# Rescheduling the transformer block's phase boundaries: maxima spread, next-batch projections moved earlier, and the MLP entry, output projection and first layernorm split into halves

A Trainium2 kernel in raw Bass, reviewed for correctness before it was run.

## The reference

~~~python
import numpy as np
import jax
import jax.numpy as jnp
def _softmax(x, axis=-1):
    return jax.nn.softmax(x, axis=axis)
def _gelu(x):
    return jax.nn.gelu(x, approximate=True)
def _silu(x):
    return jax.nn.silu(x)
def _sigmoid(x):
    return jax.nn.sigmoid(x)
def _layernorm(x, axis=-1, eps=1e-05):
    m = jnp.mean(x, axis=axis, keepdims=True)
    v = jnp.var(x, axis=axis, keepdims=True)
    return (x - m) / jnp.sqrt(v + eps)
def _scatter_add(tgt, idx, src, axis=0):
    return tgt.at[idx].add(src)
def _segment_sum(src, seg, n):
    return jax.ops.segment_sum(src, seg, n)
kernel_name = 'mk_seq_postln_d1_jaxref_r4_5eac0b'
def setup_inputs(seed: int=0):
    np.random.seed(seed)
    _w = jnp.asarray
    def _L0_attn_setup():
        import jax, jax.numpy as jnp
        import numpy as np
        D_MODEL = 256
        NUM_HEADS = 16
        D_K = 256
        D_V = 256
        D_IN = 256
        THETA = 10000.0
        B, S = (2, 512)
        def _rope(t, theta):
            hd = t.shape[-1]
            inv_freq = 1.0 / theta ** (jnp.arange(0, hd, 2, dtype=jnp.float32) / hd)
            pos = jnp.arange(t.shape[-2], dtype=jnp.float32)
            ang = pos[:, None] * inv_freq[None, :]
            cos, sin = (jnp.cos(ang), jnp.sin(ang))
            tp = t.reshape(t.shape[:-1] + (hd // 2, 2))
            t0, t1 = (tp[..., 0], tp[..., 1])
            out = jnp.stack([t0 * cos - t1 * sin, t0 * sin + t1 * cos], axis=-1)
            return out.reshape(t.shape)
        key = jax.random.key(seed)
        k1, k2, k3, k4, k5 = jax.random.split(key, 5)
        std_qkv = (2.0 / (D_IN + D_K)) ** 0.5
        std_o = (2.0 / (D_V + D_MODEL)) ** 0.5
        x = jax.random.normal(k1, (B, S, D_IN), jnp.float32)
        wq = jax.random.normal(k2, (D_IN, D_K), jnp.float32) * std_qkv
        wk = jax.random.normal(k3, (D_IN, D_K), jnp.float32) * std_qkv
        wv = jax.random.normal(k4, (D_IN, D_V), jnp.float32) * std_qkv
        wo = jax.random.normal(k5, (D_V, D_MODEL), jnp.float32) * std_o
        return {'x': x, 'wq': wq, 'wk': wk, 'wv': wv, 'wo': wo}
    _L0_attn_in = _L0_attn_setup()
    def _L0_ffn_setup():
        import jax, jax.numpy as jnp
        import numpy as np
        import math
        D_IN = 256
        FEATURES = (1024, 1024, 256)
        BATCH, SEQ = (8, 512)
        def _conn_dense(kernel_bool, x):
            w = jnp.where(kernel_bool, jnp.float32(1.0), jnp.float32(-1.0))
            return x @ w
        key = jax.random.key(seed)
        kx, kk0, kk1, kk2 = jax.random.split(key, 4)
        x = jax.random.normal(kx, (BATCH, SEQ, D_IN), dtype=jnp.float32)
        k0 = jax.random.randint(kk0, (2 * D_IN, FEATURES[0]), 0, 2).astype(jnp.bool_)
        k1 = jax.random.randint(kk1, (FEATURES[0], FEATURES[1]), 0, 2).astype(jnp.bool_)
        k2 = jax.random.randint(kk2, (FEATURES[1], FEATURES[2]), 0, 2).astype(jnp.bool_)
        s0 = jnp.asarray(1.0 / math.sqrt(2 * D_IN), dtype=jnp.float32)
        s1 = jnp.asarray(1.0 / math.sqrt(FEATURES[0]), dtype=jnp.float32)
        s2 = jnp.asarray(1.0 / math.sqrt(FEATURES[1]), dtype=jnp.float32)
        return {'x': x, 'k0': k0, 'k1': k1, 'k2': k2, 's0': s0, 's1': s1, 's2': s2}
    _L0_ffn_in = _L0_ffn_setup()
    _d = {'L0_attn_x': _L0_attn_in['x'], 'L0_attn_wq': _L0_attn_in['wq'], 'L0_attn_wk': _L0_attn_in['wk'], 'L0_attn_wv': _L0_attn_in['wv'], 'L0_attn_wo': _L0_attn_in['wo'], 'L0_ffn_k0': _L0_ffn_in['k0'], 'L0_ffn_k1': _L0_ffn_in['k1'], 'L0_ffn_k2': _L0_ffn_in['k2'], 'L0_ffn_s0': _L0_ffn_in['s0'], 'L0_ffn_s1': _L0_ffn_in['s1'], 'L0_ffn_s2': _L0_ffn_in['s2']}
    _x0 = _d['L0_attn_x']
    _d['L0_attn_x'] = jax.random.normal(jax.random.fold_in(jax.random.key(seed), 1), (8, 1024, 256), dtype=_x0.dtype)
    del _x0
    return _d
def reference(L0_attn_x, L0_attn_wq, L0_attn_wk, L0_attn_wv, L0_attn_wo, L0_ffn_k0, L0_ffn_k1, L0_ffn_k2, L0_ffn_s0, L0_ffn_s1, L0_ffn_s2):
    def _L0_attn_ref(x, wq, wk, wv, wo):
        import jax, jax.numpy as jnp
        import numpy as np
        D_MODEL = 256
        NUM_HEADS = 16
        D_K = 256
        D_V = 256
        D_IN = 256
        THETA = 10000.0
        B, S = (2, 512)
        def _rope(t, theta):
            hd = t.shape[-1]
            inv_freq = 1.0 / theta ** (jnp.arange(0, hd, 2, dtype=jnp.float32) / hd)
            pos = jnp.arange(t.shape[-2], dtype=jnp.float32)
            ang = pos[:, None] * inv_freq[None, :]
            cos, sin = (jnp.cos(ang), jnp.sin(ang))
            tp = t.reshape(t.shape[:-1] + (hd // 2, 2))
            t0, t1 = (tp[..., 0], tp[..., 1])
            out = jnp.stack([t0 * cos - t1 * sin, t0 * sin + t1 * cos], axis=-1)
            return out.reshape(t.shape)
        b, s, _ = x.shape
        hd = D_K // NUM_HEADS
        hdv = D_V // NUM_HEADS
        q = jnp.einsum('bsd,de->bse', x, wq).reshape(b, s, NUM_HEADS, hd).transpose(2, 0, 1, 3)
        k = jnp.einsum('bsd,de->bse', x, wk).reshape(b, s, NUM_HEADS, hd).transpose(2, 0, 1, 3)
        v = jnp.einsum('bsd,de->bse', x, wv).reshape(b, s, NUM_HEADS, hdv).transpose(2, 0, 1, 3)
        q = _rope(q, THETA)
        k = _rope(k, THETA)
        scale = 1.0 / jnp.sqrt(jnp.asarray(hd, jnp.float32))
        scores = jnp.einsum('hbqd,hbkd->hbqk', q, k) * scale
        causal = jnp.tril(jnp.ones((s, s), dtype=bool))
        scores = jnp.where(causal, scores, -jnp.inf)
        attn = jax.nn.softmax(scores, axis=-1)
        o = jnp.einsum('hbqk,hbkd->hbqd', attn, v)
        o = o.transpose(1, 2, 0, 3).reshape(b, s, D_V)
        return jnp.einsum('bsd,de->bse', o, wo)
    def _L0_ffn_ref(x, k0, k1, k2, s0, s1, s2):
        import jax, jax.numpy as jnp
        import numpy as np
        import math
        D_IN = 256
        FEATURES = (1024, 1024, 256)
        BATCH, SEQ = (8, 512)
        def _conn_dense(kernel_bool, x):
            w = jnp.where(kernel_bool, jnp.float32(1.0), jnp.float32(-1.0))
            return x @ w
        h = jnp.concatenate([x, -x], axis=-1)
        h = s0 * _conn_dense(k0, h)
        h = jax.nn.relu(h) * 2
        h = s1 * _conn_dense(k1, h)
        h = jax.nn.relu(h) * 2
        h = s2 * _conn_dense(k2, h)
        return h
    x = L0_attn_x
    x = _layernorm(x + _L0_attn_ref(x, L0_attn_wq, L0_attn_wk, L0_attn_wv, L0_attn_wo), axis=-1)
    x = _layernorm(x + _L0_ffn_ref(x, L0_ffn_k0, L0_ffn_k1, L0_ffn_k2, L0_ffn_s0, L0_ffn_s1, L0_ffn_s2), axis=-1)
    return x
_drawn_inputs = setup_inputs
def setup_inputs(seed=0):
    import zlib
    import numpy as np
    out = dict(_drawn_inputs(seed))
    spreads = {}
    factors = {}
    for name, (base, spread) in spreads.items():
        noise = np.random.default_rng([zlib.crc32(name.encode()), seed]).standard_normal(out[name].shape)
        drawn = base * np.exp(spread * noise) if base else spread * noise
        out[name] = jnp.asarray(drawn.astype(out[name].dtype))
    for name, factor in factors.items():
        out[name] = (out[name] * factor).astype(out[name].dtype)
    return out
~~~

## The kernel before

This version passed the check below.

Parts that the change does not touch are left out, as marked.

~~~python
from contextlib import ExitStack
import concourse.bass as bass
from concourse import mybir
import numpy as np
F32, BF16, F16, U8 = mybir.dt.float32, mybir.dt.bfloat16, mybir.dt.float16, mybir.dt.uint8
ALU, ACT, AX = mybir.AluOpType, mybir.ActivationFunctionType, mybir.AxisListType
P = 128
B, S, D = 8, 1024, 256
H, HD = 16, 16
T = S // P
F = 1024
HG = 4
G = H // HG
NC = D // P
BANK = 512
EPS = 1e-5
LOWEST = -3.0e38
SCALE = float(HD) ** -0.5
Q_PARTS = (0, 1, 2, 0, 1, 0)
K_PARTS = (0, 0, 0, 1, 1, 2)
KR = HD * len(Q_PARTS)
KM = KR + 3
W1_SCALE = 1.0 / 16
OUT_FACTOR = 2.0 * 2.0 * 2.0 / W1_SCALE
ST_UNITS = (
    ((0, 0, 512, 0),),
    ((0, 512, 1024, 0),),
    ((1, 128, 512, 0), (7, 896, 1024, 384)),
    ((2, 256, 512, 0), (6, 768, 1024, 256)),
    ((3, 384, 512, 0), (5, 640, 1024, 128)),
    ((4, 512, 1024, 0),),
    ((1, 512, 1024, 0),),
    ((2, 512, 1024, 0),),
    ((3, 512, 1024, 0),),
)
NU = len(ST_UNITS)
DIAG = tuple(tuple(c for k, a, b, c in u if a == k * P) for u in ST_UNITS)
MASKED = tuple(u for u in range(NU) if DIAG[u])
MX_UNITS = (
    ((7, 0, 512, 0),),
    ((7, 512, 1024, 0),),
    ((6, 0, 512, 0),),
    ((6, 512, 896, 0), (0, 0, 128, 384)),
    ((5, 0, 512, 0),),
    ((5, 512, 768, 0), (1, 0, 256, 256)),
    ((4, 0, 512, 0),),
    ((3, 0, 512, 0),),
    ((2, 0, 384, 0), (4, 512, 640, 384)),
)
NMX = len(MX_UNITS)
MX_STEPS = HG * NMX + 1
ROPE_BESIDE = (3, 3, 3, 3, 2, 0, 0, 0)
MX_BESIDE = ((0, 0, 0, 0, 0, 4, 4, 4, 1, 1, 1, 1), (5, 5, 5, 5, 5, 5, 5, 5, 1, 1, 1, 1))
MX_MLP = sum(map(sum, MX_BESIDE))
MX_AT = tuple(min(4, max(0, G * MX_STEPS - MX_MLP - 4 * i)) for i in range(G * NU))
assert MX_MLP + sum(MX_AT) == G * MX_STEPS and not any(MX_AT[-NU:])
STACK_OF = (0, 1, 2, 0)
V_ROW = HD + 1
LAG = 2
RING = 3
def st_ring():
    uses = []
    for g in range(G):
        for u in range(NU):
            uses += [("st", g, u, 0), ("st", g, u, 1)]
            if u == 3 and g > 0:
                uses.append(("ot", g - 1, 0, 0))
    uses.append(("ot", G - 1, 0, 0))
    return uses
ST_RING = st_ring()
SLOT = {use: i for i, use in enumerate(ST_RING)}
def take(steps, n):
    if steps is not None:
        for _ in range(n):
            next(steps, None)
def spread(n, i, of):
    return n * (i + 1) // of - n * i // of
def first(b):
    return isinstance(b, int) and b == 0
def build(nc, x, wq, wk, wv, wo, k0, k1, k2, s0, s1, s2, cos, sin, ident, tri, out, scratch):
    with ExitStack() as ctx:
        def sb(name, shape, dt):
            return ctx.enter_context(nc.sbuf_tensor(name, shape, dt))
        def sem(name):
            return ctx.enter_context(nc.semaphore(name))
        psum = ctx.enter_context(nc.psum_tensor("psum", [P, 8, BANK], F32))
        w_qkv = sb("w_qkv", [P, NC, 3, D], F32)
        w_o = sb("w_o", [P, NC, D], F32)
        w0 = sb("w0", [P, NC, F], F16)
        w1 = sb("w1", [P, F // P, F], F16)
        w2 = sb("w2", [P, F // P, D], F16)
# ... lines 92 to 180 left out
        NMASK = len(MASKED)
        MXB = G * MX_STEPS
# ... lines 183 to 186 left out
        def _(sp):
# ... lines 188 to 229 left out
            def load_x(nxt):
                sp.wait_ge(x_kept, nxt)
                sp.sem_inc(sp_passed, 1)
                sp.wait_ge(xt_mm, nxt * 2)
                sp.sem_inc(sp_passed, 1)
                sp.dma_start(x_in[:, :, :], x[nxt].rearrange("(t p) d -> p t d", p=P)).then_inc(x_loaded, 16)
            def store_out(f, c):
                sp.wait_ge(out_done, f * 8 + 4 * (c + 1))
                sp.sem_inc(sp_passed, 1)
                sp.dma_start(out[f, c * BANK:(c + 1) * BANK, :].rearrange("(t p) d -> p t d", p=P), y[:, :, :])\
                    .then_inc(out_stored, 16)
            def one(b, f, last=False):
                stack(b, 0)
                stack(b, 1)
# ... lines 244 to 270 left out
        def _(pe):
            def turn(dst, src):
                return pe.matmul(dst, src, id_sb[:, :], start=True, stop=True, is_transpose=True,
                                 skip_group_check=True)
            def turn_x(b, h):
                if h == 0:
                    pe.wait_ge(x_loaded, b * 16 + 16)
# ... lines 278 to 281 left out
                for c in range(NC):
                    for t in range(4):
                        mm = turn(psum[:, 4 + c, t * P:(t + 1) * P], x_in[:, 4 * h + t, c * P:(c + 1) * P])
                mm.then_inc(xt_mm, 1)
            def project_v(b, h):
                if h:
# ... lines 288 to 292 left out
                for t in range(4 * h, 4 * h + 4):
                    for c in range(NC):
                        mm = pe.matmul(psum[:, t // 2 - 2 * h, (t % 2) * D:(t % 2 + 1) * D],
                                       x_t[:, c, t * P:(t + 1) * P], w_qkv[:, c, 0, :],
                                       start=(c == 0), stop=(c == NC - 1), skip_group_check=True)
                mm.then_inc(v_mm, 1)
            def project_qk(b, n, h):
                bank = 6 if n == 3 else 4
                if h == 0:
                    if n == 0:
                        pe.wait_ge(xt_copied, b * 2 + 2)
                    elif n == 1:
                        pe.wait_ge(cos_done, b * 4 + 1)
                    elif first(b):
                        pe.wait_ge(cos_done, 2)
                    else:
                        pe.wait_ge(res_done, b * T - (4 if n == 2 else 0))
                for c in range(NC):
                    mm = pe.matmul(psum[:, bank + h, :],
                                   w_qkv[:, c, 1 + n % 2, (n // 2) * P:(n // 2 + 1) * P],
                                   x_t[:, c, h * BANK:(h + 1) * BANK],
                                   start=(c == 0), stop=(c == NC - 1), skip_group_check=True)
                if h:
                    mm.then_inc(qk_mm, 1)
            def turn_x1(f):
                pe.wait_ge(at_copied, f * 2 + 2)
                pe.wait_ge(x1_done, f * T + T)
                for h in range(2):
                    for c in range(NC):
                        for t in range(4):
                            mm = turn(psum[:, 2 * h + c, t * P:(t + 1) * P], x1[:, 4 * h + t, c * P:(c + 1) * P])
                    mm.then_inc(x1t_mm, 1)
            def mlp(f, k, steps=None):
                n = 0
                def bank():
                    nonlocal n
                    if n < 4:
                        if k == 0:
                            pe.wait_ge(x1_lo_done, f * 2 + 2)
                        else:
                            pe.wait_ge(y_done, f * 8 + n + 1)
                    elif n < 20:
                        pe.wait_ge(h_lo, f * 32 + 16 * k + n - 3)
                    n += 1
                    return (n - 1) % 4
                for o in range(F // P):
                    q = bank()
                    for c in range(NC):
                        for a in (x1_hi, x1_lo):
                            mm = pe.matmul(psum[:, q, :], w0[:, c, o * P:(o + 1) * P],
                                           a[:, c, k * BANK:(k + 1) * BANK],
                                           start=(c == 0 and a is x1_hi), stop=(c == NC - 1 and a is x1_lo),
                                           skip_group_check=True)
                    mm.then_inc(ff_mm, 1)
                pe.wait_ge(h_lo, f * 32 + 16 * k + 8)
                for o in range(F // P):
                    q = bank()
                    for c in range(F // P):
                        for i, a in enumerate(h1):
                            mm = pe.matmul(psum[:, q, :], w1[:, c, o * P:(o + 1) * P], a[:, c, :],
                                           start=(c == 0 and i == 0), stop=(c == 7 and i == 1),
                                           skip_group_check=True)
                        if c == 7:
                            mm.then_inc(ff_mm, 1)
                        take(steps, spread(MX_BESIDE[k][o], c, 8))
                pe.wait_ge(h_lo, f * 32 + 16 * k + 16)
                for t in range(4):
                    q = bank()
                    for c in range(F // P):
                        for i, a in enumerate(h2):
                            mm = pe.matmul(psum[:, q, 0:D], a[:, c, t * P:(t + 1) * P], w2[:, c, :],
                                           start=(c == 0 and i == 0), stop=(c == 7 and i == 1),
                                           skip_group_check=True)
                        if c == 7:
                            mm.then_inc(ff_mm, 1)
                        take(steps, spread(MX_BESIDE[k][8 + t], c, 8))
            def maxima(b):
                for e in range(MXB):
                    g, n = divmod(e, MX_STEPS)
                    j, u = divmod(n, NMX)
                    buf = STACK_OF[g]
                    if n == 0:
                        pe.wait_ge(stacked[buf], stacked_value(b, g))
                    if n == MX_STEPS - 1:
                        pe.wait_ge(m_found, b * 4 + g + 1)
                        turn(psum[:, 4 + e % 2, 0:P], m_col[:, :]).then_inc(mx_mm, 1)
                        yield
                        continue
                    if e == 0:
                        pe.wait_ge(cos_done, b * 4 + 3)
                    elif e >= 2:
                        pe.wait_ge(mx_read, b * MXB + e - 1)
                    for t, a, end, col in MX_UNITS[u]:
                        mm = pe.matmul(psum[:, 4 + e % 2, col:col + end - a],
                                       q_st[0:KR, buf, j, t * P:(t + 1) * P], k_st[0:KR, buf, j, a:end],
                                       start=True, stop=True, skip_group_check=True)
                    mm.then_inc(mx_mm, 1)
                    yield
            def ring_wait(b, f, use):
                i = SLOT[use]
                if i < 2:
                    if f is not None:
                        pe.wait_ge(y_done, f * 8 + 8)
                    else:
                        pe.wait_ge(v_copied, 2)
# ... lines 398 to 404 left out
            def scores_t(b, f, g, u, h):
# ... lines 406 to 408 left out
                for i in range(2):
                    for t, a, e, col in ST_UNITS[u]:
                        mm = pe.matmul(psum[:, q + i, col:col + e - a],
                                       k_st[0:KM, STACK_OF[g], 2 * h + i, t * P:(t + 1) * P],
                                       q_st[0:KM, STACK_OF[g], 2 * h + i, a:e],
                                       start=True, stop=True, skip_group_check=True)
                mm.then_inc(st_mm, 1)
            def times_v(b, g, u):
                if u == 0:
# ... lines 418 to 421 left out
                pe.wait_ge(exp_done, b * 72 + 18 * g + 2 * u + 2)
                if u in MASKED:
                    pe.wait_ge(mask_done, b * 4 * NMASK + NMASK * g + MASKED.index(u) + 1)
                for t, a, e, col in ST_UNITS[u]:
                    bank, first = a // BANK, a - a // BANK * BANK
                    for j in range(HG):
                        mm = pe.matmul(psum[32 * j:32 * j + 32, 6 + bank, first:first + e - a],
                                       v_all[:, t, (HG * g + j) * V_ROW:(HG * g + j) * V_ROW + 32],
                                       probs[:, (NU * g + u) % RING, j, col:col + e - a],
                                       start=(t == 0), stop=(u == NU - 1 or (bank == 0 and u == 4)),
                                       skip_group_check=True)
                mm.then_inc(pv_done, 1)
            def turn_o(b, f, g):
                pe.wait_ge(o_copied, b * 4 + g + 1)
                q = ring_wait(b, f, ("ot", g, 0, 0))
                for t in range(T):
                    mm = turn(psum[:, q + t // 4, (t % 4) * P:(t % 4 + 1) * P], o_t[:, t * P:(t + 1) * P])
                mm.then_inc(ot_mm, 1)
            def attention(b, f, steps, last):
                for g in range(G):
                    for u in range(NU):
                        n = MX_AT[NU * g + u]
                        scores_t(b, f, g, u, 0)
                        take(steps, spread(n, 0, 3))
                        scores_t(b, f, g, u, 1)
                        take(steps, spread(n, 1, 3))
                        if u == 3 and g > 0:
                            turn_o(b, f, g - 1)
                        if u >= LAG:
                            times_v(b, g, u - LAG)
                        elif g > 0:
                            times_v(b, g - 1, NU - LAG + u)
                        take(steps, spread(n, 2, 3))
                        if g == G - 1 and not last:
                            if u < 2:
                                turn_x(b + 1, u)
                            elif u < 4:
                                project_qk(b + 1, 0, u - 2)
                            elif u in (6, 7):
                                project_qk(b + 1, 1, u - 6)
                for u in range(NU - LAG, NU):
                    times_v(b, G - 1, u)
            def out_project(b, f, last):
                if not last:
                    project_v(b + 1, 0)
                turn_o(b, f, G - 1)
                if not last:
                    project_v(b + 1, 1)
                pe.wait_ge(normed, b * 4 + 4)
                for c in range(NC):
                    if c == 1 and not last:
                        pe.wait_ge(v_copied, (b + 1) * 2 + 2)
                    elif c == 1:
                        pe.wait_ge(exp_done, b * 72 + 72)
                    for t in range(T):
                        mm = turn(psum[:, 2 - 2 * c + t // 4, (t % 4) * P:(t % 4 + 1) * P],
                                  attn[:, t, c * P:(c + 1) * P])
                    mm.then_inc(at_mm, 1)
                pe.wait_ge(at_copied, b * 2 + 2)
                if not last:
                    pe.wait_ge(cos_done, (b + 1) * 4 + 2)
                pe.wait_ge(mx_read, b * MXB + MXB)
                pe.wait_ge(o_copied, b * 4 + 4)
                for t in range(T):
                    for c in range(NC):
                        mm = pe.matmul(psum[:, 4 + t // 2, (t % 2) * D:(t % 2 + 1) * D],
                                       attn_t[:, c, t * P:(t + 1) * P], w_o[:, c, :],
                                       start=(c == 0), stop=(c == NC - 1), skip_group_check=True)
                    mm.then_inc(wo_mm, 1)
            def one(b, f, last=False):
                for n in (2, 3):
                    project_qk(b, n, 0)
                    project_qk(b, n, 1)
                steps = maxima(b)
                if f is not None:
                    turn_x1(f)
                    mlp(f, 0, steps)
                    mlp(f, 1, steps)
                else:
                    take(steps, MX_MLP)
                attention(b, f, steps, last)
                out_project(b, f, last)
            pe.wait_ge(consts_in, 16 * 11)
            pe.wait_ge(ready, 1)
            turn_x(0, 0)
            turn_x(0, 1)
            for n in range(2):
                project_qk(0, n, 0)
# ... lines 510 to 520 left out
        def _(act):
            def copy_xt(b, h):
                act.wait_ge(xt_mm, b * 2 + h + 1)
                act.activation(x_t[:, :, h * BANK:(h + 1) * BANK], psum[:, 4:6, :], ACT.Copy).then_inc(xt_copied, 1)
            def copy_v(b, h):
                act.wait_ge(v_mm, b * 2 + h + 1)
                act.activation(v_ones[:, 4 * h:4 * h + 4, :, 0:HD],
                               psum[:, 0:2, :].rearrange("p b (t h d) -> p (b t) h d", t=2, d=HD),
                               ACT.Copy).then_inc(v_copied, 1)
            def turn_x1(f):
                for h in range(2):
                    act.wait_ge(x1t_mm, f * 2 + h + 1)
                    act.activation(x1_hi[:, :, h * BANK:(h + 1) * BANK], psum[:, 2 * h:2 * h + 2, :], ACT.Copy)\
                        .then_inc(x1_hi_done, 1)
            def mlp(f, k):
                for n in range(16):
                    act.wait_ge(ff_mm, f * 40 + 20 * k + n + 1)
                    h = (h1 if n < 8 else h2)[0]
                    act.activation(h[:, n % 8, :], psum[:, n % 4, :], ACT.Relu).then_inc(h_hi, 1)
            def exps(b, g, u, h):
                act.wait_ge(st_mm, b * 72 + 18 * g + 2 * u + h + 1)
                U = NU * g + u
                if U >= RING and h == 0:
                    act.wait_ge(pv_done, b * 36 + U - RING + 1)
                q = 2 * (SLOT[("st", g, u, h)] % 2)
                act.activation(probs[:, U % RING, 2 * h:2 * h + 2, :], psum[:, q:q + 2, :], ACT.Exp,
                               scale=SCALE).then_inc(exp_done, 1)
            def copy_o(b, g):
                act.wait_ge(pv_done, b * 36 + NU * (g + 1))
                if g > 0:
                    act.wait_ge(ot_mm, b * 4 + g)
                act.activation(o_t[:, :], psum[:, 6:8, :], ACT.Copy).then_inc(o_copied, 1)
            def attention(b, last):
                for g in range(G):
                    for u in range(NU):
                        exps(b, g, u, 0)
                        if u == LAG and g > 0:
                            copy_o(b, g - 1)
                        exps(b, g, u, 1)
                        if g == G - 1 and u < 2 and not last:
                            copy_xt(b + 1, u)
                copy_o(b, G - 1)
                if not last:
                    copy_v(b + 1, 0)
                    copy_v(b + 1, 1)
                for c in range(NC):
                    act.wait_ge(at_mm, b * 2 + c + 1)
                    act.activation(attn_t[:, c, :], psum[:, 2 - 2 * c:4 - 2 * c, :], ACT.Copy).then_inc(at_copied, 1)
            def one(b, f, last=False):
                if f is not None:
                    turn_x1(f)
                    mlp(f, 0)
                    mlp(f, 1)
                attention(b, last)
            act.wait_ge(pool_ready, 1)
            act.wait_ge(ready, 2)
            for h in range(2):
                copy_xt(0, h)
            for h in range(2):
                copy_v(0, h)
            one(0, None)
            with act.Fori(0, B - 2) as i:
                one(i + 1, i)
            one(B - 1, B - 2, last=True)
            turn_x1(B - 1)
            mlp(B - 1, 0)
            mlp(B - 1, 1)
        @block.gpsimd
        def _(pool):
            pool.memset(v_all[:, :, :], 1.0).then_inc(pool_ready, 1)
            def keep_x(b):
                pool.wait_ge(x_loaded, b * 16 + 16)
                if not first(b):
                    pool.wait_ge(res_done, b * T)
                pool.sem_inc(pool_passed, 1)
                pool.tensor_copy(x_res[:, :, :], x_in[:, :, :]).then_inc(x_kept, 1)
            def times_sin(b, n):
                pool.wait_ge(swap_done, b * 4 + n + 1)
                if n or not first(b):
                    pool.wait_ge(parts_done, b * 4 + n)
                pool.tensor_tensor(rest, swapped, sin_sb[:, :], ALU.mult).then_inc(sin_done, 1)
            def inv_std(done, eps_ready, n, dst, src, width):
                pool.wait_ge(eps_ready, n)
                pool.tensor_tensor(dst, src, minus_half[:, 0:width], ALU.pow).then_inc(done, 1)
            def masks(b, g):
                for i, u in enumerate(MASKED):
                    pool.wait_ge(exp_done, b * 72 + 18 * g + 2 * u + 2)
                    pool.sem_inc(pool_passed, 1)
                    for col in DIAG[u]:
                        blk = probs[:, (NU * g + u) % RING, :, col:col + P]
                        op = pool.affine_select(out=blk, in_=blk, compare_op=ALU.is_ge, fill=0.0, base=0,
                                                pattern=[[0, HG], [1, P]], channel_multiplier=-1)
                    op.then_inc(mask_done, 1)
            def one(b, f, last=False):
                keep_x(b)
                times_sin(b, 2)
                times_sin(b, 3)
                if f is not None:
                    inv_std(rstd2_done, eps2_done, f * 2 + 1, rstd2[:, :], var_eps2[:, :], 4)
                    inv_std(rstd2_done, eps2_done, f * 2 + 2, rstd2[:, :], var_eps2[:, :], 4)
                for g in range(G):
                    masks(b, g)
                if not last:
                    times_sin(b + 1, 0)
                    times_sin(b + 1, 1)
                inv_std(rstd_done, eps_done, b + 1, rstd[:, :], var_eps[:, :], T)
            pool.wait_ge(ready, 1)
            pool.wait_ge(consts_in, 16 * 11)
            times_sin(0, 0)
            times_sin(0, 1)
            one(0, None)
            with pool.Fori(0, B - 2) as i:
                one(i + 1, i)
            one(B - 1, B - 2, last=True)
            inv_std(rstd2_done, eps2_done, (B - 1) * 2 + 1, rstd2[:, :], var_eps2[:, :], 4)
            inv_std(rstd2_done, eps2_done, (B - 1) * 2 + 2, rstd2[:, :], var_eps2[:, :], 4)
        @block.vector
        def _(dve):
            dumps = [0]
            SWAP = [i ^ 1 for i in range(32)]
            def rope(b, n):
                bank = 6 if n == 3 else 4
                ps = psum[:, bank:bank + 2, :].rearrange("p b n -> p (b n)")
                dve.wait_ge(qk_mm, b * 4 + n + 1)
                dve.sem_inc(dve_passed, 1)
                dve.stream_shuffle(swapped, ps, SWAP).then_inc(swap_done, 1)
                yield
                if n or not first(b):
                    dve.wait_ge(parts_done, b * 4 + n)
                dve.tensor_tensor(turned, ps, cos_sb[:, :], ALU.mult).then_inc(cos_done, 1)
                yield
                dve.wait_ge(cos_done, b * 4 + n + 1)
                dve.wait_ge(sin_done, b * 4 + n + 1)
                dve.tensor_tensor(turned, turned, rest, ALU.add).then_inc(turned_done, 1)
                yield
                if n >= 2 or not first(b):
# ... lines 657 to 660 left out
                dve.wait_ge(hi_done, b * 4 + n + 1)
                dve.tensor_tensor(rest, turned, parts[:, n % 2, 0, :], ALU.subtract).then_inc(rest_done, 1)
                yield
                dve.wait_ge(rest_done, b * 4 + n + 1)
# ... lines 665 to 670 left out
            def turn_x1(f):
                for h in range(2):
                    dve.wait_ge(x1_hi_done, f * 2 + h + 1)
                    dve.tensor_tensor(x1_lo[:, :, h * BANK:(h + 1) * BANK], psum[:, 2 * h:2 * h + 2, :],
                                      x1_hi[:, :, h * BANK:(h + 1) * BANK], ALU.subtract).then_inc(x1_lo_done, 1)
            def mlp(f, k, late=None, steps=None):
                def lo(n):
                    h = h1 if n < 8 else h2
                    dve.wait_ge(h_hi, f * 32 + 16 * k + n + 1)
                    dve.scalar_tensor_tensor(out=h[1][:, n % 8, :], in0=psum[:, n % 4, :], scalar=0.0,
                                             in1=h[0][:, n % 8, :], op0=ALU.max, op1=ALU.subtract)\
                        .then_inc(h_lo, 1)
                for n in range(8):
                    lo(n)
# ... lines 685 to 697 left out
                for t in range(4):
                    take(steps, MX_BESIDE[k][8 + t])
                    dve.wait_ge(ff_mm, f * 40 + 20 * k + 17 + t)
                    dve.scalar_tensor_tensor(out=y[:, t, :], in0=psum[:, t, 0:D], scalar=factor[:, 0:1],
                                             in1=x1[:, 4 * k + t, :], op0=ALU.mult, op1=ALU.add)\
                        .then_inc(y_done, 1)
                for t in range(4):
                    dve.wait_ge(y_done, f * 8 + 4 * k + t + 1)
                    dve.bn_stats(stats2[:, t, :], y[:, t, :]).then_inc(stat2_done, 1)
                for t in range(4):
                    dve.wait_ge(stat2_done, f * 8 + 4 * k + t + 1)
                    dve.sem_inc(dve_passed, 1)
                    dve.bn_aggr(mean_var2[:, t, :], stats2[:, t, :]).then_inc(aggr2_done, 1)
                dve.wait_ge(aggr2_done, f * 8 + 4 * k + 4)
                dve.tensor_scalar(var_eps2[:, :], mean_var2[:, :, 1], EPS, None, ALU.add).then_inc(eps2_done, 1)
            def finish(f, k):
                dve.wait_ge(rstd2_done, f * 2 + k + 1)
                for t in range(4):
                    dve.tensor_scalar(y[:, t, :], y[:, t, :], mean_var2[:, t, 0:1], rstd2[:, t:t + 1],
                                      ALU.subtract, ALU.mult).then_inc(out_done, 1)
            def maxima(b):
                for e in range(MXB):
# ... lines 720 to 742 left out
                    if n == MX_STEPS - 2:
                        dve.wait_ge(mx_read, b * MXB + e + 1)
                        if g or not first(b):
                            dve.wait_ge(mx_mm, b * MXB + g * MX_STEPS)
                        dve.tensor_reduce(m_col[:, 0:HG * T], mx[:, g % 2].rearrange("p j t a -> p (j t) a"), AX.X,
                                          ALU.max).then_inc(m_found, 1)
                    yield
            def split_maxima(b, g, e):
                mt = psum[0:HG * T, 4 + e % 2, 0:P]
                dve.wait_ge(mx_mm, b * MXB + e + 1)
                dve.wait_ge(m_rows, b * 192 + 48 * g)
                dve.tensor_scalar(m_parts[:, 0, :], mt, -1.0, None, ALU.mult).then_inc(m_hi, 1)
                dve.wait_ge(m_hi, b * 4 + g + 1)
                dve.scalar_tensor_tensor(out=m_rest[:, :], in0=mt, scalar=-1.0, in1=m_parts[:, 0, :],
                                         op0=ALU.mult, op1=ALU.subtract).then_inc(mx_read, 1)
                dve.wait_ge(mx_read, b * MXB + e + 1)
                dve.tensor_copy(m_parts[:, 1, :], m_rest[:, :]).then_inc(m_mid, 1)
                dve.wait_ge(m_mid, b * 4 + g + 1)
                dve.tensor_tensor(m_parts[:, 2, :], m_rest[:, :], m_parts[:, 1, :], ALU.subtract)\
                    .then_inc(m_split, 1)
            def normalise(b, g):
                q = 2 * (SLOT[("ot", g, 0, 0)] % 2)
                o = psum[:, q:q + 2, :].rearrange("p b (t j d) -> p (b t) j d", t=4, j=HG)
                dve.wait_ge(ot_mm, b * 4 + g + 1)
                if g or not first(b):
                    dve.wait_ge(normed, b * 4 + g)
                dve.reciprocal(recip[:, :, :], o[:, :, :, HD]).then_inc(recip_done, 1)
                dve.wait_ge(recip_done, b * 4 + g + 1)
                if g == 0 and not first(b):
                    dve.wait_ge(at_mm, b * 2)
                dst = attn[:, :, HG * HD * g:HG * HD * (g + 1)].rearrange("p t (j d) -> p t j d", j=HG)
                dve.tensor_tensor(dst, o[:, :, :, 0:HD],
                                  recip[:, :, :].unsqueeze(3).to_broadcast([P, T, HG, HD]), ALU.mult)\
                    .then_inc(normed, 1)
            def attention(b, f, steps, last):
                for g in range(G):
                    for u in range(NU):
                        take(steps, MX_AT[NU * g + u])
                        if g == 0 and u == 0 and f is not None:
                            finish(f, 1)
                        if u == 3 and g > 0:
                            normalise(b, g - 1)
                if last:
                    normalise(b, G - 1)
                else:
                    run(rope(b + 1, 0))
                    second = rope(b + 1, 1)
                    take(second, 2)
                    normalise(b, G - 1)
                    run(second)
            def norm1(b):
                for t in range(T):
                    dve.wait_ge(wo_mm, b * T + t // 2 * 2 + 2)
                    if t == 0:
                        dve.wait_ge(x_kept, b + 1)
                        if not first(b):
                            dve.wait_ge(y_done, b * 8)
                            dve.wait_ge(x1t_mm, b * 2)
                    dve.tensor_tensor(x1[:, t, :], psum[:, 4 + t // 2, (t % 2) * D:(t % 2 + 1) * D],
                                      x_res[:, t, :], ALU.add).then_inc(res_done, 1)
                for t in range(T):
                    dve.wait_ge(res_done, b * T + t + 1)
                    dve.bn_stats(stats[:, t, :], x1[:, t, :]).then_inc(stat_done, 1)
                for t in range(T):
                    dve.wait_ge(stat_done, b * T + t + 1)
                    dve.sem_inc(dve_passed, 1)
                    dve.bn_aggr(mean_var[:, t, :], stats[:, t, :]).then_inc(aggr_done, 1)
                dve.wait_ge(aggr_done, b * T + T)
                dve.tensor_scalar(var_eps[:, :], mean_var[:, :, 1], EPS, None, ALU.add).then_inc(eps_done, 1)
                dve.wait_ge(rstd_done, b + 1)
                for t in range(T):
                    dve.tensor_scalar(x1[:, t, :], x1[:, t, :], mean_var[:, t, 0:1], rstd[:, t:t + 1],
                                      ALU.subtract, ALU.mult).then_inc(x1_done, 1)
            def run(gen):
                for _ in gen:
                    pass
            def chain(*gens):
                for gen in gens:
                    yield from gen
            def one(b, f, last=False):
                late, steps = chain(rope(b, 2), rope(b, 3)), maxima(b)
                if f is not None:
                    turn_x1(f)
                    mlp(f, 0, late, steps)
                    mlp(f, 1, None, steps)
                else:
                    run(late)
                    take(steps, MX_MLP)
                attention(b, f, steps, last)
                norm1(b)
            dve.memset(m_col[:, :], 0.0)
# ... lines 834 to 837 left out
            step = sem("setup_step")
            dve.tensor_scalar(s_sign[:, :], s_in[:, :], 0.0, 2.0, ALU.is_ge, ALU.mult).then_inc(step, 1)
            dve.wait_ge(step, 1)
            dve.tensor_scalar(s_sign[:, :], s_sign[:, :], -1.0, None, ALU.add).then_inc(step, 1)
            dve.wait_ge(step, 2)
            dve.tensor_tensor(s_abs[:, :], s_in[:, :], s_sign[:, :], ALU.mult).then_inc(step, 1)
            dve.wait_ge(step, 3)
            dve.tensor_tensor(s_prod[:, :], s_abs[:, 0:1], s_abs[:, 1:2], ALU.mult).then_inc(step, 1)
            dve.wait_ge(step, 4)
            dve.scalar_tensor_tensor(out=factor[:, :], in0=s_prod[:, :], scalar=OUT_FACTOR, in1=s_in[:, 2:3],
                                     op0=ALU.mult, op1=ALU.mult).then_inc(step, 1)
            dve.tensor_tensor(w0[:, :, :], k0_u8[:, 0:2, :], k0_u8[:, 2:4, :], ALU.subtract).then_inc(step, 1)
            dve.tensor_scalar(w1[:, :, :], k1_u8, 2.0 * W1_SCALE, -W1_SCALE, ALU.mult, ALU.add).then_inc(step, 1)
            dve.tensor_scalar(w2[:, :, :], k2_u8, 2.0, -1.0, ALU.mult, ALU.add).then_inc(step, 1)
            dve.wait_ge(step, 8)
            dve.tensor_scalar(w0[:, :, :], w0[:, :, :], s_sign[:, 0:1], None, ALU.mult).then_inc(step, 1)
            dve.tensor_scalar(w1[:, :, :], w1[:, :, :], s_sign[:, 1:2], None, ALU.mult).then_inc(ready, 1)
            dve.wait_ge(pool_ready, 1)
            dve.wait_ge(consts_in, 16 * 11)
# ... lines 857 to 866 left out
NAMES = ("x", "wq", "wk", "wv", "wo", "k0", "k1", "k2", "s0", "s1", "s2")
# ... lines 868 to 874 left out
def kernel(L0_attn_x, L0_attn_wq, L0_attn_wk, L0_attn_wv, L0_attn_wo, L0_ffn_k0, L0_ffn_k1, L0_ffn_k2,
# ... lines 876 to 898 left out
    ins = [nc.dram_tensor(f"in_{n}", a.shape, mybir.dt.from_np(a.dtype), kind="ExternalInput").ap()
           for n, a in arrays.items()]
    out = nc.dram_tensor("out", (B, S, D), F32, kind="ExternalOutput").ap()
    scratch = nc.dram_tensor("scratch", (2, 2, 3, P, S), BF16).ap()
# ... lines 903 to 906 left out
~~~

## The change

The change shortens stalls where one phase of a batch hands over to the next. Score-maximum steps are spread evenly over 25 attention slots. The next batch's x transposes and first Q/K projections move earlier, with its RoPE running beside the last head group. Whole-phase waits become half or per-chunk waits in the x1 transpose, the MLP layers, the attention-output transpose, the output projection and the first layernorm, so consumers start on the first half while the second is still being produced.

~~~diff
--- before.py
+++ after.py
@@ -21,8 +21,10 @@
 KR = HD * len(Q_PARTS)
 KM = KR + 3
 W1_SCALE = 1.0 / 16
 OUT_FACTOR = 2.0 * 2.0 * 2.0 / W1_SCALE
+def spread(n, i, of):
+    return n * (i + 1) // of - n * i // of
 ST_UNITS = (
     ((0, 0, 512, 0),),
     ((0, 512, 1024, 0),),
     ((1, 128, 512, 0), (7, 896, 1024, 384)),
@@ -49,11 +51,12 @@
 )
 NMX = len(MX_UNITS)
 MX_STEPS = HG * NMX + 1
 ROPE_BESIDE = (3, 3, 3, 3, 2, 0, 0, 0)
-MX_BESIDE = ((0, 0, 0, 0, 0, 4, 4, 4, 1, 1, 1, 1), (5, 5, 5, 5, 5, 5, 5, 5, 1, 1, 1, 1))
+MX_BESIDE = ((0, 0, 0, 0, 0, 4, 4, 4, 2, 2, 2, 2), (5, 5, 5, 5, 5, 5, 5, 5, 2, 2, 2, 2))
 MX_MLP = sum(map(sum, MX_BESIDE))
-MX_AT = tuple(min(4, max(0, G * MX_STEPS - MX_MLP - 4 * i)) for i in range(G * NU))
+MX_SLOTS = (G - 1) * NU - 2
+MX_AT = tuple(spread(G * MX_STEPS - MX_MLP, i, MX_SLOTS) if i < MX_SLOTS else 0 for i in range(G * NU))
 assert MX_MLP + sum(MX_AT) == G * MX_STEPS and not any(MX_AT[-NU:])
 STACK_OF = (0, 1, 2, 0)
 V_ROW = HD + 1
 LAG = 2
@@ -72,10 +75,8 @@
 def take(steps, n):
     if steps is not None:
         for _ in range(n):
             next(steps, None)
-def spread(n, i, of):
-    return n * (i + 1) // of - n * i // of
 def first(b):
     return isinstance(b, int) and b == 0
 def build(nc, x, wq, wk, wv, wo, k0, k1, k2, s0, s1, s2, cos, sin, ident, tri, out, scratch):
     with ExitStack() as ctx:
@@ -315,10 +316,10 @@
                 if h:
                     mm.then_inc(qk_mm, 1)
             def turn_x1(f):
                 pe.wait_ge(at_copied, f * 2 + 2)
-                pe.wait_ge(x1_done, f * T + T)
                 for h in range(2):
+                    pe.wait_ge(x1_done, f * T + 4 * h + 4)
                     for c in range(NC):
                         for t in range(4):
                             mm = turn(psum[:, 2 * h + c, t * P:(t + 1) * P], x1[:, 4 * h + t, c * P:(c + 1) * P])
                     mm.then_inc(x1t_mm, 1)
@@ -327,9 +328,9 @@
                 def bank():
                     nonlocal n
                     if n < 4:
                         if k == 0:
-                            pe.wait_ge(x1_lo_done, f * 2 + 2)
+                            pe.wait_ge(x1_lo_done, f * 2 + 1 + n // 2)
                         else:
                             pe.wait_ge(y_done, f * 8 + n + 1)
                     elif n < 20:
                         pe.wait_ge(h_lo, f * 32 + 16 * k + n - 3)
@@ -343,23 +344,25 @@
                                            a[:, c, k * BANK:(k + 1) * BANK],
                                            start=(c == 0 and a is x1_hi), stop=(c == NC - 1 and a is x1_lo),
                                            skip_group_check=True)
                     mm.then_inc(ff_mm, 1)
-                pe.wait_ge(h_lo, f * 32 + 16 * k + 8)
                 for o in range(F // P):
                     q = bank()
                     for c in range(F // P):
+                        if o == 0:
+                            pe.wait_ge(h_lo, f * 32 + 16 * k + c + 1)
                         for i, a in enumerate(h1):
                             mm = pe.matmul(psum[:, q, :], w1[:, c, o * P:(o + 1) * P], a[:, c, :],
                                            start=(c == 0 and i == 0), stop=(c == 7 and i == 1),
                                            skip_group_check=True)
                         if c == 7:
                             mm.then_inc(ff_mm, 1)
                         take(steps, spread(MX_BESIDE[k][o], c, 8))
-                pe.wait_ge(h_lo, f * 32 + 16 * k + 16)
                 for t in range(4):
                     q = bank()
                     for c in range(F // P):
+                        if t == 0:
+                            pe.wait_ge(h_lo, f * 32 + 16 * k + 8 + c + 1)
                         for i, a in enumerate(h2):
                             mm = pe.matmul(psum[:, q, 0:D], a[:, c, t * P:(t + 1) * P], w2[:, c, :],
                                            start=(c == 0 and i == 0), stop=(c == 7 and i == 1),
                                            skip_group_check=True)
@@ -440,8 +443,11 @@
             def attention(b, f, steps, last):
                 for g in range(G):
                     for u in range(NU):
                         n = MX_AT[NU * g + u]
+                        if g == G - 1 and u == 0 and not last:
+                            project_qk(b + 1, 0, 0)
+                            project_qk(b + 1, 0, 1)
                         scores_t(b, f, g, u, 0)
                         take(steps, spread(n, 0, 3))
                         scores_t(b, f, g, u, 1)
                         take(steps, spread(n, 1, 3))
@@ -451,15 +457,12 @@
                             times_v(b, g, u - LAG)
                         elif g > 0:
                             times_v(b, g - 1, NU - LAG + u)
                         take(steps, spread(n, 2, 3))
-                        if g == G - 1 and not last:
-                            if u < 2:
-                                turn_x(b + 1, u)
-                            elif u < 4:
-                                project_qk(b + 1, 0, u - 2)
-                            elif u in (6, 7):
-                                project_qk(b + 1, 1, u - 6)
+                        if g == G - 2 and u >= NU - 2 and not last:
+                            turn_x(b + 1, u - NU + 2)
+                        if g == G - 1 and u in (4, 5) and not last:
+                            project_qk(b + 1, 1, u - 4)
                 for u in range(NU - LAG, NU):
                     times_v(b, G - 1, u)
             def out_project(b, f, last):
                 if not last:
@@ -467,23 +470,25 @@
                 turn_o(b, f, G - 1)
                 if not last:
                     project_v(b + 1, 1)
                 pe.wait_ge(normed, b * 4 + 4)
-                for c in range(NC):
-                    if c == 1 and not last:
+                for h in range(2):
+                    if h == 1 and not last:
                         pe.wait_ge(v_copied, (b + 1) * 2 + 2)
-                    elif c == 1:
+                    elif h == 1:
                         pe.wait_ge(exp_done, b * 72 + 72)
-                    for t in range(T):
-                        mm = turn(psum[:, 2 - 2 * c + t // 4, (t % 4) * P:(t % 4 + 1) * P],
-                                  attn[:, t, c * P:(c + 1) * P])
+                    for c in range(NC):
+                        for t in range(4):
+                            mm = turn(psum[:, 2 - 2 * h + c, t * P:(t + 1) * P],
+                                      attn[:, 4 * h + t, c * P:(c + 1) * P])
                     mm.then_inc(at_mm, 1)
-                pe.wait_ge(at_copied, b * 2 + 2)
                 if not last:
                     pe.wait_ge(cos_done, (b + 1) * 4 + 2)
                 pe.wait_ge(mx_read, b * MXB + MXB)
                 pe.wait_ge(o_copied, b * 4 + 4)
                 for t in range(T):
+                    if t % 4 == 0:
+                        pe.wait_ge(at_copied, b * 2 + t // 4 + 1)
                     for c in range(NC):
                         mm = pe.matmul(psum[:, 4 + t // 2, (t % 2) * D:(t % 2 + 1) * D],
                                        attn_t[:, c, t * P:(t + 1) * P], w_o[:, c, :],
                                        start=(c == 0), stop=(c == NC - 1), skip_group_check=True)
@@ -552,21 +557,22 @@
                 act.activation(o_t[:, :], psum[:, 6:8, :], ACT.Copy).then_inc(o_copied, 1)
             def attention(b, last):
                 for g in range(G):
                     for u in range(NU):
-                        exps(b, g, u, 0)
                         if u == LAG and g > 0:
                             copy_o(b, g - 1)
+                        exps(b, g, u, 0)
                         exps(b, g, u, 1)
-                        if g == G - 1 and u < 2 and not last:
-                            copy_xt(b + 1, u)
+                        if g == G - 2 and u >= NU - 2 and not last:
+                            copy_xt(b + 1, u - NU + 2)
                 copy_o(b, G - 1)
                 if not last:
                     copy_v(b + 1, 0)
                     copy_v(b + 1, 1)
-                for c in range(NC):
-                    act.wait_ge(at_mm, b * 2 + c + 1)
-                    act.activation(attn_t[:, c, :], psum[:, 2 - 2 * c:4 - 2 * c, :], ACT.Copy).then_inc(at_copied, 1)
+                for h in range(2):
+                    act.wait_ge(at_mm, b * 2 + h + 1)
+                    act.activation(attn_t[:, :, h * BANK:(h + 1) * BANK], psum[:, 2 - 2 * h:4 - 2 * h, :], ACT.Copy)\
+                        .then_inc(at_copied, 1)
             def one(b, f, last=False):
                 if f is not None:
                     turn_x1(f)
                     mlp(f, 0)
@@ -601,10 +607,10 @@
                 pool.tensor_tensor(rest, swapped, sin_sb[:, :], ALU.mult).then_inc(sin_done, 1)
             def inv_std(done, eps_ready, n, dst, src, width):
                 pool.wait_ge(eps_ready, n)
                 pool.tensor_tensor(dst, src, minus_half[:, 0:width], ALU.pow).then_inc(done, 1)
-            def masks(b, g):
-                for i, u in enumerate(MASKED):
+            def masks(b, g, which=MASKED):
+                for u in which:
                     pool.wait_ge(exp_done, b * 72 + 18 * g + 2 * u + 2)
                     pool.sem_inc(pool_passed, 1)
                     for col in DIAG[u]:
                         blk = probs[:, (NU * g + u) % RING, :, col:col + P]
@@ -617,14 +623,18 @@
                 times_sin(b, 3)
                 if f is not None:
                     inv_std(rstd2_done, eps2_done, f * 2 + 1, rstd2[:, :], var_eps2[:, :], 4)
                     inv_std(rstd2_done, eps2_done, f * 2 + 2, rstd2[:, :], var_eps2[:, :], 4)
-                for g in range(G):
+                for g in range(G - 1):
                     masks(b, g)
+                masks(b, G - 1, MASKED[:1])
                 if not last:
                     times_sin(b + 1, 0)
+                masks(b, G - 1, MASKED[1:])
+                if not last:
                     times_sin(b + 1, 1)
-                inv_std(rstd_done, eps_done, b + 1, rstd[:, :], var_eps[:, :], T)
+                for h in range(2):
+                    inv_std(rstd_done, eps_done, b * 2 + h + 1, rstd[:, 4 * h:4 * h + 4], var_eps[:, 4 * h:4 * h + 4], 4)
             pool.wait_ge(ready, 1)
             pool.wait_ge(consts_in, 16 * 11)
             times_sin(0, 0)
             times_sin(0, 1)
@@ -774,46 +784,49 @@
                 dve.tensor_tensor(dst, o[:, :, :, 0:HD],
                                   recip[:, :, :].unsqueeze(3).to_broadcast([P, T, HG, HD]), ALU.mult)\
                     .then_inc(normed, 1)
             def attention(b, f, steps, last):
-                for g in range(G):
+                for g in range(G - 1):
                     for u in range(NU):
                         take(steps, MX_AT[NU * g + u])
                         if g == 0 and u == 0 and f is not None:
                             finish(f, 1)
                         if u == 3 and g > 0:
                             normalise(b, g - 1)
-                if last:
-                    normalise(b, G - 1)
-                else:
-                    run(rope(b + 1, 0))
-                    second = rope(b + 1, 1)
-                    take(second, 2)
-                    normalise(b, G - 1)
-                    run(second)
+                ahead = None if last else rope(b + 1, 0)
+                take(ahead, 5)
+                normalise(b, G - 2)
+                if not last:
+                    run(ahead)
+                    run(rope(b + 1, 1))
+                normalise(b, G - 1)
             def norm1(b):
-                for t in range(T):
-                    dve.wait_ge(wo_mm, b * T + t // 2 * 2 + 2)
-                    if t == 0:
-                        dve.wait_ge(x_kept, b + 1)
-                        if not first(b):
-                            dve.wait_ge(y_done, b * 8)
-                            dve.wait_ge(x1t_mm, b * 2)
-                    dve.tensor_tensor(x1[:, t, :], psum[:, 4 + t // 2, (t % 2) * D:(t % 2 + 1) * D],
-                                      x_res[:, t, :], ALU.add).then_inc(res_done, 1)
-                for t in range(T):
-                    dve.wait_ge(res_done, b * T + t + 1)
-                    dve.bn_stats(stats[:, t, :], x1[:, t, :]).then_inc(stat_done, 1)
-                for t in range(T):
-                    dve.wait_ge(stat_done, b * T + t + 1)
-                    dve.sem_inc(dve_passed, 1)
-                    dve.bn_aggr(mean_var[:, t, :], stats[:, t, :]).then_inc(aggr_done, 1)
-                dve.wait_ge(aggr_done, b * T + T)
-                dve.tensor_scalar(var_eps[:, :], mean_var[:, :, 1], EPS, None, ALU.add).then_inc(eps_done, 1)
-                dve.wait_ge(rstd_done, b + 1)
-                for t in range(T):
-                    dve.tensor_scalar(x1[:, t, :], x1[:, t, :], mean_var[:, t, 0:1], rstd[:, t:t + 1],
-                                      ALU.subtract, ALU.mult).then_inc(x1_done, 1)
+                for h in range(2):
+                    tiles = range(4 * h, 4 * h + 4)
+                    for t in tiles:
+                        dve.wait_ge(wo_mm, b * T + t // 2 * 2 + 2)
+                        if t == 0:
+                            dve.wait_ge(x_kept, b + 1)
+                            if not first(b):
+                                dve.wait_ge(y_done, b * 8)
+                                dve.wait_ge(x1t_mm, b * 2)
+                        dve.tensor_tensor(x1[:, t, :], psum[:, 4 + t // 2, (t % 2) * D:(t % 2 + 1) * D],
+                                          x_res[:, t, :], ALU.add).then_inc(res_done, 1)
+                    for t in tiles:
+                        dve.wait_ge(res_done, b * T + t + 1)
+                        dve.bn_stats(stats[:, t, :], x1[:, t, :]).then_inc(stat_done, 1)
+                    for t in tiles:
+                        dve.wait_ge(stat_done, b * T + t + 1)
+                        dve.sem_inc(dve_passed, 1)
+                        dve.bn_aggr(mean_var[:, t, :], stats[:, t, :]).then_inc(aggr_done, 1)
+                    dve.wait_ge(aggr_done, b * T + 4 * h + 4)
+                    dve.tensor_scalar(var_eps[:, 4 * h:4 * h + 4], mean_var[:, 4 * h:4 * h + 4, 1], EPS, None,
+                                      ALU.add).then_inc(eps_done, 1)
+                for h in range(2):
+                    dve.wait_ge(rstd_done, b * 2 + h + 1)
+                    for t in range(4 * h, 4 * h + 4):
+                        dve.tensor_scalar(x1[:, t, :], x1[:, t, :], mean_var[:, t, 0:1], rstd[:, t:t + 1],
+                                          ALU.subtract, ALU.mult).then_inc(x1_done, 1)
             def run(gen):
                 for _ in gen:
                     pass
             def chain(*gens):
~~~

## The check

The check is the build for the chip, then a run in the instruction-level simulator with its race detector on. The run must end, and the outputs must be finite and agree with the reference within bounds. The ways it can end:

A. it passes
B. a data race: two accesses to the same memory (SBUF, PSUM or DRAM) that nothing orders, a PSUM bank conflict among them
C. a semaphore race: a wait that different increments can meet, or an increment or clear that is not ordered with a wait and can change what the wait sees
D. deadlock or hang: instructions wait on each other for ever, whether the build finds the cycle, the simulator stops, or the run times out
E. NaN or inf turns up in an output or on the way
F. wrong values: finite, but they differ from the reference by more than the check allows
G. a read of memory that was never written or still holds another tile's data, or an access out of bounds
H. the build refuses the kernel: no space, an operand or instruction that the hardware rules do not allow, or a check of the builder such as low-precision accumulation
I. the chip stops the program with an error

## The review, before the run

**Step counts.** `MX_STEPS` is 37, so there are 148 maxima steps per batch. `MX_MLP` is 20 + 48 = 68, leaving 80 over `MX_SLOTS` = 25, which is 3 or 4 per slot. The last step falls in g=2, u=6, and the assert holds. PE's three-way `spread` and DVE's `take` consume equal totals. Group 3's maxima start in slot 13 (g=1, u=4), after group 0's scores free stack 0 at slot 8. Group 1's split (e=73) is in slot 1, still after `finish(f, 1)` in slot 0.

**Banks 4 and 5 (least trust).** `turn_x(b + 1, 0)` now runs at g=2, u=7, before group 3's scores. It can no longer rely on anything those scores wait for. It must wait for the final `mx_read`, because DVE's last split reads bank 5. That guard is in lines not shown. The gap fits a non-first-batch wait plus an `else` waiting on `xt_copied`, and `out_project` waits on `mx_read` explicitly, so the guard is probable. The rest is visible:
- `project_qk(b+1, 0)` waits `xt_copied` +2.
- `project_qk(b+1, 1)` waits `cos_done` +1.
- The output projection waits `cos_done` +2.

**Deadlock around group 3.**
- Scores (3, u=4, h=1) reuse the ring slot of `turn_o` g=2, so they need `normed` b*4+3.
- DVE now reaches that after five RoPE yields, the third of which needs `sin_done`.
- Pool issues that after `masks(b, G - 1, MASKED[:1])`, which needs only the exps of (3,0).
- From Pool and ACT's `copy_o`, PE reaches u=4, h=0 needing only mask 0 and `o_copied` b*4+3, so there is no cycle through Pool.
- Mask u=2, behind `times_sin(b+1,0)`, is first needed by `times_v(3,2)` at u=4.
- The second RoPE's sine follows mask u=5 and needs nothing from PE after u=5.
- `normalise(b, G - 1)` comes last on DVE and is first needed in `out_project`.

**ACT order.** `copy_o` before `exps(g,2,0)` waits for `times_v(g-1,8)`, which PE issues at u=1. `copy_xt` at g=2, u=7 and 8 matches PE's `turn_x`. The write to `x_t` follows `xt_mm`, hence all earlier PE reads of `x_t`.

**MLP entry.** `x1_lo_done, f*2+1+n//2` gives +1 for banks 0 and 1, and +2 for banks 2 and 3. For k=0 only the first 512 columns are read. DVE waited on `x1_hi_done`, so ACT's reads are ordered too.

**Per-chunk waits.** `h_lo` c+1 covers both halves of `h1[c]`; +8+c+1 covers `h2[c]`. `bank()` still waits h_lo 5 at n=8 and 13 at n=16 for the reused bank. At k=1, o=0 the third maxima step needs a DVE read issued after `lo(7)`. From PE, that depends only on matmuls already issued, so it cannot block.

**Output transpose.** h=0 uses banks 2,3 after `normed`. The last ring index is 75, which is odd and means banks 2,3. h=1 uses banks 0,1 after `v_copied`, or after `exp_done` on the last batch. Shapes agree: `[P,2,512]` into `attn_t[:, :, half]`. Tiles 0–3 wait `at_copied` +1 and tiles 4–7 wait +2. There are still two increments per batch.

**Layernorm halves.** `eps_done` and `rstd_done` rise twice per batch, and every visible wait uses b*2+h+1. The `var_eps` and `rstd` halves are disjoint. `aggr_done` b*T+4h+4 orders each half. `res_done` still counts t = 0..7, so `project_qk` n=2 (b*T−4) and n=3 remain right. `x1_done` +4 covers tiles 0–3; DVE writes the others meanwhile.

**Masks.** Five increments per group, in the same order.

**Boundary batches.** Batch 0 takes 68 steps at once, staying within groups 0 and 1. On the last batch, `take(None, 5)` returns and no next-batch work is issued.

**Numerics.** The arithmetic is the same, only regrouped; no uninitialised reads are added.

The remaining doubt is the hidden SP order of `load_x`. Its visible waits, `x_kept` and `xt_mm`, are met early.

A 87%, B 5%, C 1%, D 4%, E 0.5%, F 1%, G 0.5%, H 0.7%, I 0.3%

Forecast: A.

## The result

The version passed the check.

## Which parts matter

Each of these was run through the same check:

- the change without its part at lines 319 to 347 (from `pe.wait_ge(x1_done, f * T + T)`) of the kernel before: passed the check
- the change without its part at lines 486 to 568 (from `for c in range(NC):`) of the kernel before: deadlocked ("DeadlockException: Deadlock detected! / simulate(): machine quiescent with 37 timeline(s) still parked — deadlock: /   core 0 I-1257: parked on DeviceAcquire { device: Engine { engine: PE, component: WAIT_STAGE }, role: OTHER, parts: DeviceParts { mask: 65535, mode: 0 } }")
- the change without its part at lines 605 to 815 (from `def masks(b, g):`) of the kernel before: passed the check

## Why

The whole version passed, and the three runs with a part left out show which place is tight.

**PE and ACT around the next batch's x.** This is the place the runs settle. PE now issues `turn_x(b + 1, u - NU + 2)` at g=2, u=7 and 8. It issues `project_qk(b + 1, 0, 0)` at g=3, u=0, ahead of `scores_t(b, f, g, u, 0)`. That projection first executes `pe.wait_ge(xt_copied, b * 2 + 2)` for batch b+1.

ACT supplies those counts because `copy_xt(b + 1, u - NU + 2)` also moved to g=2, u=7 and 8, before any `exps` of group 3. Putting back lines 486 to 568 returns `copy_xt` to after `exps(b, g, u, 1)` of group 3, and that run deadlocked.
- In code order, ACT then stands at `exps(b, 3, 0, 0)`, waiting on `st_mm` from group 3's first scores.
- PE's scores stand behind a projection that waits on `xt_copied`.
- The copies that raise `xt_copied` stand behind that same `exps` on ACT.

The tool text names only a PE wait stage, so the cycle is read from the code. PE may park earlier, in `turn_x`, whose waits are partly left out above.

**DVE and Pool around group 3.** DVE takes five steps of `rope(b + 1, 0)` before `normalise(b, G - 2)`; the third needs `sin_done`. Pool issues that multiply after `masks(b, G - 1, MASKED[:1])`, which needs only the exponentials of u=0.

A slip would be the new DVE order with all five masks first.
- The mask of u=4 needs the exponentials of both halves of u=4.
- The second half's scores reuse the ring slot of group 2's `turn_o`, which `normalise(b, G - 2)` reads.
- DVE would be waiting for the multiply behind that mask.

That mixture was not run, and the ring wait is left out above. The run without lines 605 to 815 restores both old orders together and passes, so the Pool and DVE part is not needed for correctness; it has to stay consistent within itself.

**Layernorm halves.** `inv_std` waits `b * 2 + h + 1`, and DVE raises `eps_done` twice per batch. DVE's `rstd_done` wait uses the same count. PE waits `x1_done, f * T + 4 * h + 4`, and DVE finishes tiles in order. An old count of b + 1 on one side would have let a half be read early; not run.

**MLP entry.** `x1_lo_done, f * 2 + 1 + n // 2` frees banks 0 and 1 after DVE's first subtraction and banks 2 and 3 after the second. Using + 1 for all four would let a matmul write bank 2 under DVE's read; not run. The run without lines 319 to 347 restores the coarser `x1_done` and `x1_lo_done` waits and the whole first-layer `h_lo` wait, keeps the per-chunk `h_lo` waits, and passes; so those splits are not needed for correctness.

**Output transpose.** Half h fills bank 2 - 2h + c. ACT copies both banks into `attn_t[:, :, h * BANK:(h + 1) * BANK]`. PE waits `at_copied, b * 2 + t // 4 + 1`, one count per half. The deadlocked run also lost this wait and the new copy layout, but a removed wait cannot close a cycle. It says nothing about what those lines guard.

**Not settled.** The waits inside `turn_x` that guard banks 4 and 5, the SP order and the ring wait are left out above; the pass covers them without showing them. Moving `copy_o` ahead of `exps` was not tested alone. No timing is shown.

## On a chip

The Trainium skill's page "PSUM — Partial Sum Buffer" says the hardware does not arbitrate two engines on one bank and quadrant: it raises an error, and colliding reads mostly return wrong data. The earlier reuse of banks 4 and 5 and the half-by-half reuse of banks 0 to 3 therefore rest on the semaphore waits in the code and on each engine's program order. No run on a chip is shown, and none shows whether the version is faster.

## The review in hindsight

The forecast of A was right. A sound step was tracing group 3 across engines: the mask call ahead of the sine multiply "needs only the exps of (3,0)", and mask u=2 "is first needed by `times_v(3,2)` at u=4". As far as the printed code shows, that rules out a cycle through Pool and DVE.

One closure was thin. The review disposed of the move that the deadlocked run, read with the code, shows to be essential in a single clause: "`copy_xt` at g=2, u=7 and 8 matches PE's `turn_x`." The conclusion was correct. It did not say that `project_qk(b + 1, 0, 0)` now stands ahead of group 3's first scores and so needs both copies to precede `exps(b, 3, 0, 0)`. Its deadlock list did not trace ACT's wait at `exps(b, 3, 0, 0)`, although the printed code shows that chain.

It named the guard on banks 4 and 5 as least trusted; those lines are left out above, and the pass shows that the check found no fault there, not which wait provides the order.

## What to carry to other kernels

When work is moved earlier in one engine's program, find the engine that answers it and check whether its answer must move too, so that it does not stand behind something the moved work now holds up. Write out the waiter and holder in code order on both sides. Here a run that kept PE's projections ahead of group 3's scores but put back ACT's copies, along with other lines, deadlocked, while putting back the old Pool and DVE order, or the coarser MLP-entry waits, still passed. When a wait is split into halves, check that producer and consumer use the same count per trip and the same half of each buffer.
